# A change to a kernel

A Trainium2 kernel in raw Bass. Each change is traced through the code before it is run; then its result is given, and at the end why.

## The inputs

The reference program's inputs, by name, type and shape:

~~~text
x: float32 [16, 1024, 512]
ctx_1024: float32 [16, 64, 512]
fside_Bx16_0: float32 [16, 16]
L0_xattn_ln1_w: float32 [512]
L0_xattn_ln1_b: float32 [512]
L0_xattn_ln2_w: float32 [512]
L0_xattn_ln2_b: float32 [512]
L0_xattn_Wq: float32 [512, 1024]
L0_xattn_Wkv: float32 [512, 2048]
L0_xattn_Wout: float32 [1024, 512]
L0_ffn_weight: float32 [512, 512]
L0_ffn_aux_weight1: float32 [512, 512]
L0_ffn_aux_weight2: float32 [512, 512]
L0_ffn_bias: float32 [512]
~~~

## The kernel

This version passes the check below. Parts that the changes do not touch are left out, as marked.

~~~python
from contextlib import ExitStack
import numpy as np
import concourse.bass as bass
from concourse import mybir
F32 = mybir.dt.float32
F32R = mybir.dt.float32r
ALU = mybir.AluOpType
ACT = mybir.ActivationFunctionType
AX_X = mybir.AxisListType.X
P = 128
BANK = 512
EPS = 1e-5
B, ROWS, D = 16, 1024, 512
CTX, H, DH = 64, 16, 64
INNER = H * DH
PAIRS = H // 2
DC = D // P
TPB = ROWS // P
T = B * TPB
RING = 4
SCALE = DH ** -0.5
assert DH == CTX == P // 2 and D == BANK and INNER == 2 * BANK and TPB == 8 and TPB % RING == 0
def build(nc, x, x_turned, ctx_rows, fs_cols, ln1_w, ln1_b, ln2_w, ln2_b, wqT, wkv, wout, ffn_wT, aux1T, aux2,
          ffn_bias, ident_in, out):
    kv_scratch = nc.dram_tensor("kv_scratch", (2, PAIRS, P, B, CTX), F32, kind="Internal").ap()
# ... lines 26 to 28 left out
    with ExitStack() as ctx:
        def sb(name, cols, dt=F32):
            return ctx.enter_context(nc.sbuf_tensor(name, [P, cols], dt))
        def sem(name):
            return ctx.enter_context(nc.semaphore(name))
# ... lines 34 to 42 left out
        with nc.sbuf_tensor("stage_more", [P, 4 * D], F32) as stage_more:
# ... lines 44 to 62 left out
        def carve():
            at = [0]
            def take(cols):
                at[0] += cols
                assert at[0] <= 15 * D
                return area[:, at[0] - cols:at[0]]
            return take
# ... lines 70 to 74 left out
        take = carve()
        xr = [take(D) for _ in range(RING)]
        S = [take(INNER) for _ in range(2)]
        xT = [take(D) for _ in range(2)]
# ... lines 79 to 83 left out
        banks = [ctx.enter_context(nc.psum_tensor(f"bank{i}", [P, BANK], F32)) for i in range(8)]
# ... lines 85 to 88 left out
        def at_least(eng, s, n):
            if not isinstance(n, int) or n > 0:
                eng.wait_ge(s, n)
        def passes(eng, ps, pairs, wait_lo=None, last=True):
            n = 0
            for sh, _, mh, ml in pairs:
                for mv in (mh, ml):
                    mm = eng.matmul(ps, sh, mv, start=(n == 0), stop=False)
                    n += 1
            if wait_lo:
                wait_lo()
            for k, (_, sl, mh, _) in enumerate(pairs):
                mm = eng.matmul(ps, sl, mh, start=False, stop=(k == len(pairs) - 1))
            return mm
        RING_W = 5
        stage = stage + [stage_more[:, i * 2 * D:(i + 1) * 2 * D] for i in range(2)]
        wk_v = wkv.rearrange("(k p) (s n) -> s k p n", p=P, s=2)
        pairs_of = lambda w: w.rearrange("(g k p) n -> g p k n", p=P, k=2)
        A1, A2, W = pairs_of(aux1T), pairs_of(aux2), pairs_of(ffn_wT)
        WQ, WO = pairs_of(wqT), pairs_of(wout)
        chunks = []
        for g in range(2):
            chunks += [(A1[g], M_hi, M_lo, g * 1024, None), (A2[g], Wq_hi, Wq_lo, g * 1024, None)]
        chunks += [(W[g], M_hi, M_lo, 2048 + g * 1024, None) for g in range(2)]
        chunks += [(wk_v[0, k], Wo_hi, Wo_lo, k * 1024, None) for k in range(4)]
        WV_FIRST = len(chunks)
        chunks += [(wk_v[1, k], M_hi, M_lo, k * 1024, "w3") for k in range(4)]
        WQ_FIRST = len(chunks)
        chunks += [(WQ[g], Wq_hi, Wq_lo, g * 1024, "w3") for g in range(4)]
        chunks += [(WO[g], Wo_hi, Wo_lo, g * 1024, "k") for g in range(4)]
        CHUNKS = len(chunks)
        turn_bank, prod_ps = banks[0:4], banks[4:8]
        CTX_TILES = B * CTX // P
        pe_steps = [("mix", 0), ("mix", 1), ("turn", 0), ("w3", 0), ("turn", 1), ("w3", 1), ("turn", 2),
                    ("w3", 2), ("turn", 3), ("w3", 3)]
        steps = [("split", 0), ("split", 1), ("stats", 0), ("norm", 0), ("split", 2), ("split", 3), ("stats", 1),
                 ("center", 4), ("center", 5), ("norm", 1), ("split", 4), ("a12", 0), ("a12", 1), ("split", 5),
                 ("a12", 2), ("a12", 3), ("turn", 0), ("load", 3), ("stats", 2), ("norm", 2),
                 ("split", 6), ("split", 7), ("turn", 1), ("load", 4), ("stats", 3), ("norm", 3), ("w3", 0),
                 ("split", 8), ("w3", 1), ("turn", 2), ("load", 5), ("split", 9), ("w3", 2), ("turn", 3), ("load", 6),
                 ("w3", 3), ("stats", 4), ("norm", 4), ("stats", 5), ("norm", 5)]
        beside = {0: [("turn", 4), ("load", 7), ("stats", 6), ("norm", 6)], 1: [("split", 10)],
                  2: [("stats", 7), ("norm", 7), ("split", 11)], 3: [("turn", 5)], 4: [("split", 12)],
                  5: [("turn", 6)], 6: [("turn", 7)], 7: [("split", 13)], 16: [("factors", 0)],
                  22: [("k0", 0)], 27: [("x0", 0)]}
        for g in range(4):
            beside[(8, 9, 11, 13)[g]] = [("fold", g), ("center", WQ_FIRST + g)]
            beside[10 + 2 * g] = [("split", WQ_FIRST + g)] + beside.get(10 + 2 * g, [])
            beside[17 + g] = [("split", WQ_FIRST + 4 + g)]
        for n in range(4 * PAIRS):
            pe_steps += [("kv", n)] + {0: [("turn", 4)], 2: [("turn", 5)], 4: [("turn", 6)], 5: [("turn", 7)]}.get(n, [])
            steps += [("kv", n)] + beside.get(n, [])
        kv_where = lambda n: (n // 16, (n // 8) % 2, n % 8)
        s_const, s_ones, s_ident, s_ln1, s_rows = (sem(n) for n in ("s_const", "s_ones", "s_ident", "s_ln1", "s_rows"))
        s_stage = [sem(f"s_stage{i}") for i in range(RING_W)]
        s_ctx = [sem(f"s_ctx{i}") for i in range(3)]
        CENTERED = {c: n for n, c in enumerate((4, 5, *range(WQ_FIRST, WQ_FIRST + 4)))}
        s_wbn, s_wag, s_wc = sem("s_wbn"), sem("s_wag"), sem("s_wc")
        s_bq, s_fold, s_fac = sem("s_bq"), sem("s_fold"), sem("s_fac")
        s_shi, s_slo = sem("s_shi"), sem("s_slo")
        s_cbn, s_cag, s_cv, s_crs, s_cz, s_czw, s_czb = (sem(n) for n in (
            "s_cbn", "s_cag", "s_cv", "s_crs", "s_cz", "s_czw", "s_czb"))
        s_a12, s_w3, s_turn = ([sem(f"{n}{w}") for w in ("", "_hi", "_lo")] for n in ("s_a12", "s_w3", "s_turn"))
        s_kv, s_kvo = sem("s_kv"), sem("s_kvo")
        s_kvst = [sem(f"s_kvst{i}") for i in range(2)]
        def evacuated(step, i):
            if step == "turn":
                cut = lambda y: y.rearrange("p (k r) -> p k r", k=DC)
                return [cut(y[:, :])[:, :, i * P:(i + 1) * P] for y in (N_hi, N_lo)] + [cut(turn_bank[i % 4][:])]
            hi, lo, col = (Wq_hi, Wq_lo, 2048) if step == "a12" else (W3_hi, W3_lo, 0)
            return [y[:, col + i * D:col + (i + 1) * D] for y in (hi, lo)] + [prod_ps[i][:]]
        sems_of = {"a12": s_a12, "w3": s_w3, "turn": s_turn}
        ctx_t = ctx_rows.rearrange("(n p) d -> n p d", p=P)
        def setup_sp(sp):
            def load_chunk(c):
                at_least(sp, s_slo, c - RING_W + 1)
                dst, src = stage[c % RING_W], chunks[c][0]
                if len(src.shape) == 3:
                    dst = dst.rearrange("p (k n) -> p k n", k=2)
                sp.dma_start(dst, src).then_inc(s_stage[c % RING_W], 16)
            def load_row(row, dst, s):
                sp.dma_start(dst, row.rearrange("(a n) -> a n", a=1).to_broadcast([P, D])).then_inc(s, 16)
            def load_ctx(i):
                sp.dma_start(ctx_in[i % 3], ctx_t[i]).then_inc(s_ctx[i % 3], 16)
            load_chunk(0)
            load_chunk(1)
            load_ctx(0)
            load_chunk(2)
            load_row(ln1_w, ln1_w_row, s_ln1)
            load_row(ln1_b, ln1_b_row, s_ln1)
            load_chunk(3)
            load_ctx(1)
            sp.dma_start(ident[:], ident_in).then_inc(s_ident, 16)
            load_chunk(4)
            for step, i in steps:
                if step == "split" and i + RING_W < CHUNKS:
                    load_chunk(i + RING_W)
                if step == "load":
                    sp.wait_ge(s_turn[0], i - 2)
                    load_ctx(i)
                if step == "split" and i == 0:
                    load_ctx(2)
                if step == "w3" and i == 0:
                    load_row(ln2_w, ln2_w_row, s_rows)
                    load_row(ln2_b, ln2_b_row, s_rows)
                    load_row(ffn_bias, ffn_bias_row[:], s_rows)
                    sp.dma_start(fs[:], fs_cols).then_inc(s_rows, 16)
                if step == "kv":
                    which, half, p = kv_where(i)
                    sp.wait_ge(s_kvo, i + 1)
                    sp.dma_start(kv_scratch[which, p, :, half * 8:half * 8 + 8, :],
                                 kv_out[i % 2].rearrange("p (b j) -> p b j", b=8)).then_inc(s_kvst[i % 2], 16)
                if step == "k0":
                    for q in s_kvst:
                        sp.wait_ge(q, 16 * 8)
                    sp.wait_ge(s_fold, 4)
                    load_k(sp, 0)
                if step == "x0":
                    sp.wait_ge(s_slo, CHUNKS)
                    load_x(sp, 0, 0)
                    load_x(sp, 1, 1)
                    sp.wait_ge(s_bq, 2 * 4)
                    load_xT(sp, 0, 0)
            for q in s_kvst:
                sp.wait_ge(q, 16 * 16)
            load_xT(sp, 1, 1)
            load_v(sp, 0)
        def setup_pool(pool):
            pool.memset(minus_half[:], -0.5).then_inc(s_const, 1)
            pool.wait_ge(s_const, 1)
            for step, i in steps:
                if step == "stats":
                    pool.wait_ge(s_cv, i + 1)
                    at_least(pool, s_cz, i)
                    pool.tensor_tensor(rs1[:], var1[:], minus_half[:], ALU.pow).then_inc(s_crs, 1)
                if step == "norm":
                    z = ctx_in[i % 3]
                    if i == 0:
                        pool.wait_ge(s_ln1, 2 * 16)
                    pool.wait_ge(s_cz, i + 1)
                    pool.tensor_tensor(z, z, ln1_w_row, ALU.mult).then_inc(s_czw, 1)
                    pool.wait_ge(s_czw, i + 1)
                    pool.tensor_tensor(z, z, ln1_b_row, ALU.add).then_inc(s_czb, 1)
                if step == "center":
                    n = CENTERED[i]
                    pool.wait_ge(s_wag, 2 * n + 2)
                    rows = stage[i % RING_W].rearrange("p (k d) -> p k d", k=2)
                    means = mv_w[:].rearrange("p (i k s) -> p i k s", i=2, k=2)[:, n % 2, :, 0:1].to_broadcast([P, 2, D])
                    pool.tensor_tensor(rows, rows, means, ALU.subtract).then_inc(s_wc, 1)
                if step == "k0":
                    pool.wait_ge(s_fac, 3)
                    k_prepare_pool(pool, 0)
                    ku_split_lo(pool, 0)
                if step == "x0":
                    pow1(pool, 0)
        def setup_act(act):
            for step, i in steps:
                if step == "split":
                    _, hi, _, col, gate = chunks[i]
                    if i in CENTERED:
                        act.wait_ge(s_wc, CENTERED[i] + 1)
                    else:
                        act.wait_ge(s_stage[i % RING_W], 16 * (i // RING_W + 1))
                    if gate == "w3":
                        act.wait_ge(s_w3[0], 4)
                    if gate == "k":
                        act.wait_ge(s_kv, 16)
                    act.copy(hi[:, col:col + 1024], stage[i % RING_W]).then_inc(s_shi, 1)
                if step in sems_of:
                    made, to_hi, _ = sems_of[step]
                    hi, _, ps = evacuated(step, i)
                    act.wait_ge(made, i + 1)
                    act.copy(hi, ps).then_inc(to_hi, 1)
                if step == "kv":
                    act.wait_ge(s_kv, i + 1)
                    at_least(act, s_kvst[i % 2], 16 * (i // 2))
                    act.copy(kv_out[i % 2], prod_ps[i % 4][:]).then_inc(s_kvo, 1)
                if step == "k0":
                    k_prepare_act(act, 0)
        def setup_dve(dve):
            dve.memset(zero_col[:], 0.0).then_inc(s_ones, 1)
            for half in range(2):
                dve.memset(half_ones[half][:].bitcast(F32), 0.0).then_inc(s_ones, 1)
            dve.memset(bd[:].bitcast(F32), 0.0).then_inc(s_ones, 1)
            dve.wait_ge(s_ones, 4)
            for half in range(2):
                dve.memset(half_ones[half][half * DH:(half + 1) * DH, :].bitcast(F32), 1.0).then_inc(s_ones, 1)
            for step, i in steps:
                if step == "stats":
                    at_least(dve, s_cz, i)
                    dve.wait_ge(s_ctx[i % 3], 16 * (i // 3 + 1))
                    dve.bn_stats(bn1[:], ctx_in[i % 3]).then_inc(s_cbn, 1)
                    dve.wait_ge(s_cbn, i + 1)
                    dve.bn_aggr(mv1[:], bn1[:]).then_inc(s_cag, 1)
                    dve.wait_ge(s_cag, i + 1)
                    dve.tensor_scalar(var1[:], mv1[:, 1:2], EPS, None, ALU.add).then_inc(s_cv, 1)
                if step == "norm":
                    dve.wait_ge(s_crs, i + 1)
                    dve.tensor_scalar(ctx_in[i % 3], ctx_in[i % 3], mv1[:, 0:1], rs1[:, 0:1],
                                      ALU.subtract, ALU.mult).then_inc(s_cz, 1)
                if step == "split":
                    _, hi, lo, col, _ = chunks[i]
                    src = stage[i % RING_W]
# ... lines 292 to 294 left out
                if step in sems_of:
# ... lines 296 to 298 left out
                    dve.tensor_tensor(lo, ps, hi.bitcast(F32), ALU.subtract).then_inc(to_lo, 1)
                if step == "fold":
                    c = WQ_FIRST + i
                    src = stage[c % RING_W]
                    if i == 0:
# ... lines 304 to 313 left out
                    dve.tensor_tensor(v, v, ln2_w_row.unsqueeze(1).to_broadcast([P, 2, D]), ALU.mult).then_inc(s_fold, 1)
                if step == "center":
                    dve.wait_ge(s_stage[i % RING_W], 16 * (i // RING_W + 1))
                    if i >= WQ_FIRST:
                        dve.wait_ge(s_fold, i - WQ_FIRST + 1)
                    at_least(dve, s_wc, CENTERED[i] - 1)
                    for k in range(2):
# ... lines 321 to 324 left out
                        dve.bn_aggr(mv_w[:, 2 * (n % 4):2 * (n % 4) + 2], bn_w[:]).then_inc(s_wag, 1)
                if step == "factors":
                    dve.tensor_scalar(F_fac[:], fs[:], SCALE, SCALE, ALU.mult, ALU.add).then_inc(s_fac, 1)
                    dve.wait_ge(s_fac, 1)
# ... lines 329 to 332 left out
                    dve.scalar_tensor_tensor(out=U_fac[:], in0=fs[:], scalar=SCALE, in1=U_fac[:],
                                             op0=ALU.mult, op1=ALU.add).then_inc(s_fac, 1)
                if step == "k0":
                    diag_lo(dve, s_kh, s_kp, 0)
                if step == "x0":
                    ln1_stats(dve, 0, 0)
        def setup_pe(pe):
            for step, i in pe_steps:
                if step == "mix":
                    ks = (2 * i, 2 * i + 1)
                    st = lambda y, k: y[:, k * D + m * P:k * D + (m + 1) * P]
                    mo = lambda y, k: y[:, k * D:(k + 1) * D]
                    pe.wait_ge(s_shi, 2 * i + 2)
                    for m in range(4):
                        for k in ks:
                            pe.matmul(prod_ps[m][:], st(M_hi, k), mo(Wq_hi, k), start=(k == 0), stop=False)
                    pe.wait_ge(s_slo, 2 * i + 2)
                    for m in range(4):
                        for k in ks:
                            pe.matmul(prod_ps[m][:], st(M_hi, k), mo(Wq_lo, k), start=False, stop=False)
                            mm = pe.matmul(prod_ps[m][:], st(M_lo, k), mo(Wq_hi, k), start=False, stop=(k == 3))
                        if i == 1:
                            mm.then_inc(s_a12[0], 1)
                if step == "w3":
                    if i == 0:
                        pe.wait_ge(s_slo, 6)
                        pe.wait_ge(s_a12[2], 4)
                    st = lambda y, k: y[:, 2048 + k * D + i * P:2048 + k * D + (i + 1) * P]
                    mo = lambda y, k: y[:, 2048 + k * D:2048 + (k + 1) * D]
                    passes(pe, prod_ps[i][:], [(st(M_hi, k), st(M_lo, k), mo(Wq_hi, k), mo(Wq_lo, k))
                                               for k in range(DC)]).then_inc(s_w3[0], 1)
                if step == "turn":
                    if i == 0:
                        pe.wait_ge(s_ident, 16)
                    at_least(pe, s_turn[2], i - 3)
                    pe.wait_ge(s_czb, i + 1)
                    for k in range(DC):
                        tr = pe.transpose(turn_bank[i % 4][:, k * P:(k + 1) * P], ctx_in[i % 3][:, k * P:(k + 1) * P], ident[:])
                    tr.then_inc(s_turn[0], 1)
                if step == "kv":
                    which, half, p = kv_where(i)
                    if i == 0:
                        pe.wait_ge(s_slo, WV_FIRST)
                    if i == 16:
                        pe.wait_ge(s_slo, WQ_FIRST)
                    if i in (0, 8):
                        pe.wait_ge(s_turn[2], 4 + 4 * half)
                    if i < 4:
                        pe.wait_ge(s_w3[2], i + 1)
                    else:
                        pe.wait_ge(s_kvo, i - 3)
                    w = (M_hi, M_lo) if which else (Wo_hi, Wo_lo)
                    st = lambda y, k: y[:, k * INNER + p * P:k * INNER + (p + 1) * P]
                    mo = lambda y, k: y[:, k * 1024 + half * BANK:k * 1024 + (half + 1) * BANK]
                    passes(pe, prod_ps[i % 4][:], [(st(w[0], k), st(w[1], k), mo(N_hi, k), mo(N_lo, k))
                                                   for k in range(DC)]).then_inc(s_kv, 1)
        two = lambda name: [sem(f"{name}{i}") for i in range(2)]
        s_xin = [sem(f"s_xin{i}") for i in range(RING)]
        s_xout = [sem(f"s_xout{i}") for i in range(RING)]
        s_kin, s_vin = sem("s_kin"), sem("s_vin")
        s_bn1, s_ag1, s_var1, s_rs1 = (sem(n) for n in ("s_bn1", "s_ag1", "s_var1", "s_rs1"))
        s_bn2, s_ag2, s_var2, s_rs2 = (sem(n) for n in ("s_bn2", "s_ag2", "s_var2", "s_rs2"))
        s_xT = two("s_xT")
        s_xTh, s_xTl = sem("s_xTh"), sem("s_xTl")
        s_x2T, s_x2Th, s_x2Tl = sem("s_x2T"), sem("s_x2Th"), sem("s_x2Tl")
        s_sc, s_sb, s_mx, s_sub, s_ex = two("s_sc"), two("s_sb"), two("s_mx"), two("s_sub"), two("s_ex")
        s_sum, s_inv, s_p = two("s_sum"), two("s_inv"), two("s_p")
        s_pT, s_pTh, s_pTl = two("s_pT"), two("s_pTh"), two("s_pTl")
        s_o, s_x2, s_f, s_fb, s_th, s_y = (sem(n) for n in ("s_o", "s_x2", "s_f", "s_fb", "s_th", "s_y"))
        s_m, s_mh, s_mr, s_mq, s_mlg, s_mlv = (sem(n) for n in ("s_m", "s_mh", "s_mr", "s_mq", "s_mlg", "s_mlv"))
        s_n, s_nh, s_nl = sem("s_n"), sem("s_nh"), sem("s_nl")
        s_bi, s_bs = two("s_bi"), sem("s_bs")
        s_ku, s_ks, s_kuh, s_kh, s_kp = (sem(n) for n in ("s_ku", "s_ks", "s_kuh", "s_kh", "s_kp"))
        s_kul = sem("s_kul")
        s_vh, s_vp = sem("s_vh"), sem("s_vp")
        heads = lambda a: a.rearrange("p (h j) -> p h j", j=CTX)
        half_of = lambda a, q: a[:, q * BANK:(q + 1) * BANK]
        H2 = H // 2
        def diag(part, half):
            blocks = bd[half * DH:(half + 1) * DH, :].rearrange("p (q c) -> p q c", c=2 * P)
            return blocks[:, :, part * P + half * CTX:part * P + (half + 1) * CTX]
        def bd_cols(p, part, n=1):
            return bd[:, (2 * p + part) * P:(2 * p + part + n) * P]
        def dense(y, half):
            return y[half * DH:(half + 1) * DH, :].rearrange("p (q j) -> p q j", j=CTX)
        def of_batch(y, b):
            return y[:, bass.ds(b * PAIRS, PAIRS)].unsqueeze(2).to_broadcast([P, PAIRS, CTX])
        def load_x(sp, u, r):
            at_least(sp, s_xout[r], 4 * (u - r) if not isinstance(u, int) else 16 * (u // RING))
            sp.dma_start(xr[r], x_t[bass.ds(u, 1), :, :].rearrange("o p d -> (o p) d")).then_inc(s_xin[r], 16)
        def load_xT(sp, u, r):
            at_least(sp, s_xTl, u - 1)
            sp.dma_start(xT[r], xT_t[bass.ds(u, 1), :, :].rearrange("o p c -> (o p) c")).then_inc(s_xT[r], 16)
        def x_loaded(eng, u, r):
            eng.wait_ge(s_xin[r], 4 * (u - r) + 16)
        def load_kv(sp, which, b, s):
            src = kv_scratch[which].rearrange("q p b j -> b p q j")[bass.ds(b, 1)].rearrange("o p q j -> (o p) q j")
            sp.dma_start(kvf.rearrange("p (q j) -> p q j", j=CTX), src).then_inc(s, 16)
        def load_k(sp, b):
            at_least(sp, s_vp, b)
            load_kv(sp, 0, b, s_kin)
        def load_v(sp, b):
            sp.wait_ge(s_kp, b + 1)
            load_kv(sp, 1, b, s_vin)
        def k_prepare_pool(pool, b):
            pool.wait_ge(s_kin, 16 * b + 16)
            q = lambda a: a.rearrange("p (q j) -> p q j", j=CTX)
            pool.tensor_tensor(q(kus), q(kvf), of_batch(U_fac, b), ALU.mult).then_inc(s_ku, 1)
            pool.wait_ge(s_ku, b + 1)
            pool.tensor_tensor(q(kvf), q(kvf), of_batch(F_fac, b), ALU.mult).then_inc(s_ks, 1)
        def ku_split_lo(pool, b):
            pool.wait_ge(s_kuh, b + 1)
            pool.tensor_tensor(ku_lo[:], kus, ku_hi[:].bitcast(F32), ALU.subtract).then_inc(s_kul, 1)
        def diag_lo(dve, s_hi, s_done, b):
            dve.wait_ge(s_hi, b + 1)
            for half in range(2):
                last = dve.tensor_tensor(diag(1, half), dense(kvf, half), diag(0, half).bitcast(F32), ALU.subtract)
            last.then_inc(s_done, 1)
        def k_prepare_act(act, b):
            at_least(act, s_bi[1], b)
            act.wait_ge(s_ku, b + 1)
            act.copy(ku_hi[:], kus).then_inc(s_kuh, 1)
            at_least(act, s_n, 8 * b)
            act.wait_ge(s_ks, b + 1)
            for half in range(2):
                last = act.copy(diag(0, half), dense(kvf, half))
            last.then_inc(s_kh, 1)
        def v_prepare_act(act, b):
            act.wait_ge(s_vin, 16 * b + 16)
            act.wait_ge(s_m, 16 * b + 16)
            for half in range(2):
                last = act.copy(diag(0, half), dense(kvf, half))
            last.then_inc(s_vh, 1)
        m_where = lambda c: ((c // 2) % 4, 2 * (c // 8) + c % 2)
        in_pairs = lambda a: a.rearrange("p (i n) -> p i n", i=2)
        def m_ps(c, s):
            return fold_ps[c % 4][:].rearrange("p (i s n) -> p i s n", i=2, s=2)[:, :, s, :]
        def m_part(y, c, dt=F32R):
            dc, g = m_where(c)
            col = dc * INNER + g * 2 * P
            return in_pairs(y[:, col:col + 2 * P].bitcast(dt))
        def m_bank_read(pe, b8, c):
            if c % 2:
                pe.wait_ge(s_mlv, b8 + c // 2 + 1)
            else:
                pe.wait_ge(s_mr, 2 * b8 + c + 1)
                pe.wait_ge(s_mq, b8 + c // 2 + 1)
        def fold_m_pe(pe, b8, cs, free=lambda c: None):
            for c in cs:
                if c == 0:
                    pe.wait_ge(s_kp, b8 // 8 + 1)
                if c < 4:
                    free(c)
                else:
                    m_bank_read(pe, b8, c - 4)
                dc, g = m_where(c)
# ... lines 489 to 495 left out
        def bias_pe(pe, b8):
            pe.wait_ge(s_kul, b8 // 8 + 1)
            for half in range(2):
                pe.matmul(bias_ps[half][:], half_ones[half][:], ku_hi[:], start=True, stop=False)
                pe.matmul(bias_ps[half][:], half_ones[half][:], ku_lo[:], start=False, stop=True).then_inc(s_bi[half], 1)
        def m_act(act, b8, cs):
            for c in cs:
                act.wait_ge(s_m, 2 * b8 + c + 1)
                if c % 2 == 0:
                    k = c // 2
                    if k >= 2:
                        act.wait_ge(s_mlg, b8 + k - 1)
                    act.copy(in_pairs(m_cross[k % 2]), m_ps(c, 1)).then_inc(s_mq, 1)
                act.copy(m_part(M_hi, c), m_ps(c, 0)).then_inc(s_mh, 1)
        def m_dve(dve, b8, cs):
            for c in cs:
                k = c // 2
                rest = in_pairs((m_rest_v if c % 2 else m_rest_g)[k % 2])
                if c == 1:
                    dve.wait_ge(s_kul, b8 // 8 + 1)
                if k >= 2:
                    dve.wait_ge(s_mlv if c % 2 else s_mlg, b8 + k - 1)
                dve.wait_ge(s_mh, 2 * b8 + c + 1)
                dve.tensor_tensor(rest, m_ps(c, 0), m_part(M_hi, c, F32), ALU.subtract).then_inc(s_mr, 1)
                if c % 2:
                    dve.wait_ge(s_mr, 2 * b8 + c + 1)
                    dve.tensor_tensor(m_part(M_lo, c), m_ps(c, 1), rest, ALU.add).then_inc(s_mlv, 1)
        def m_pool(pool, b8, ks):
            for k in ks:
                pool.wait_ge(s_mr, 2 * b8 + 2 * k + 1)
                pool.wait_ge(s_mq, b8 + k + 1)
                pool.tensor_tensor(m_part(M_lo, 2 * k), in_pairs(m_rest_g[k % 2]), in_pairs(m_cross[k % 2]),
                                   ALU.add).then_inc(s_mlg, 1)
        def fold_n_pe(pe, b8, ps, free):
            pe.wait_ge(s_vp, b8 // 8 + 1)
            for p in ps:
                if p < 4:
                    free(p)
                else:
                    pe.wait_ge(s_nl, b8 + p - 3)
                mo = lambda y: y[:, p * D:(p + 1) * D]
                passes(pe, fold_ps[p % 4][:], [(bd_cols(p, 0), bd_cols(p, 1), mo(Wo_hi), mo(Wo_lo))]).then_inc(s_n, 1)
        def fold_hi(act, b8, cs, produced, done, dst):
            for c in cs:
                act.wait_ge(produced, b8 + c + 1)
                act.copy(dst(c), fold_ps[c % 4][:]).then_inc(done, 1)
        def fold_lo(dve, b8, cs, produced, done, hi, lo):
            for c in cs:
                dve.wait_ge(produced, b8 + c + 1)
                dve.tensor_tensor(lo(c), fold_ps[c % 4][:], hi(c).bitcast(F32), ALU.subtract).then_inc(done, 1)
        def bias_copy(dve, b8):
            for half in range(2):
                dve.wait_ge(s_bi[half], b8 // 8 + 1)
                last = dve.tensor_copy(bias.rearrange("p (q s j) -> p q s j", s=2, j=CTX)[:, :, half, :],
                                       bias_ps[half][:].rearrange("p (q j) -> p q j", j=CTX))
            last.then_inc(s_bs, 1)
        n_cols = lambda y, c: y[:, c * D:(c + 1) * D]
        N_fold = (s_nh, s_nl, lambda c: n_cols(N_hi, c), lambda c: n_cols(N_lo, c))
        def layernorm_stats(dve, src, bn, mv, var, s_bn_, s_ag_, s_var_, s_rs_, u, mul, add, between=None):
            dve.bn_stats(bn[:], src).then_inc(s_bn_, 1)
            dve.wait_ge(s_bn_, u + 1)
            if between:
                between()
            dve.bn_aggr(mv[:], bn[:]).then_inc(s_ag_, 1)
            dve.wait_ge(s_ag_, u + 1)
            at_least(dve, s_rs_, u)
            dve.tensor_scalar(var[:], mv[:, 1:2], mul, add, ALU.mult, ALU.add).then_inc(s_var_, 1)
        def turn(pe, ps, src, s):
            for k in range(4):
                tr = pe.transpose(ps[:, k * P:(k + 1) * P], src[:, k * P:(k + 1) * P], ident[:])
            tr.then_inc(s, 1)
        def ln1_stats(dve, u, r, between=None):
            x_loaded(dve, u, r)
            layernorm_stats(dve, xr[r], bn1, mv1, var1, s_bn1, s_ag1, s_var1, s_rs1, u, 1.0 + EPS,
                            EPS * EPS, between)
        def pow1(pool, u):
            pool.wait_ge(s_var1, u + 1)
            at_least(pool, s_sb[1], u)
            pool.tensor_tensor(rs1[:], var1[:], minus_half[:], ALU.pow).then_inc(s_rs1, 1)
        def xT_split_hi(act, u, r):
            act.wait_ge(s_xT[r], 8 * (u - r) + 16)
            at_least(act, s_sc[1], u)
            act.copy(xT_hi[:], xT[r]).then_inc(s_xTh, 1)
        def xT_split_lo(dve, u, r):
            dve.wait_ge(s_xTh, u + 1)
            at_least(dve, s_sc[1], u)
            dve.tensor_tensor(xT_lo[:], xT[r], xT_hi[:].bitcast(F32), ALU.subtract).then_inc(s_xTl, 1)
        def parts(t, m):
            known = isinstance(t, int)
            return dict(scores=not known or t < T, following=not known or t + 1 < T,
                        attn=not known or 1 <= t <= T, chain=not known or t >= 2,
                        fold_m=m == 7 and (not known or t + 1 < T), fold_n=m == 0 and (not known or t < T),
                        more=not known or t + TPB < T)
        def ended(t, m):
            back = [2]
            if isinstance(t, int):
                back = [] if t < 2 or t == T else [2] if t < T else [3, 2]
            return [(t - k, (m - k) % RING) for k in back]
        def slot_sp(sp, t, m):
            has = parts(t, m)
            if has["more"] and m == 2:
                load_k(sp, (t + 6) // 8)
            if has["chain"]:
                sp.wait_ge(s_y, t - 1)
                r = (m - 2) % RING
                sp.dma_start(out_t[bass.ds(t - 2, 1), :, :].rearrange("o p d -> (o p) d"), xr[r]).then_inc(s_xout[r], 16)
            if not isinstance(t, int) or t + 2 < T:
                load_xT(sp, t + 2, m % 2)
                load_x(sp, t + 2, (m + 2) % RING)
            if has["more"] and m == 5:
                load_v(sp, (t + 3) // 8)
        def slot_pe(pe, t, m):
            has = parts(t, m)
            first = isinstance(t, int) and t == 0
            attn_first = isinstance(t, int) and t == T
            def turn_x2():
                pe.wait_ge(s_x2, t - 1)
                at_least(pe, s_x2Tl, t - 2)
                turn(pe, x2T_ps, xr[(m - 2) % RING], s_x2T)
            if has["scores"]:
                pe.wait_ge(s_xTh, t + 1)
                for q in range(2):
# ... lines 618 to 628 left out
                    passes(pe, S_ps[q][:], [(st(xT_hi, k), st(xT_lo, k), mo(M_hi, k), mo(M_lo, k)) for k in range(DC)],
                           (lambda: pe.wait_ge(s_xTl, t + 1)) if q == 0 else None).then_inc(s_sc[q], 1)
            def chain():
                pe.wait_ge(s_x2Th, t - 1)
                at_least(pe, s_fb, t - 2)
                st = lambda y, k: y[:, k * P:(k + 1) * P]
                mo = lambda y, k: y[:, k * D:(k + 1) * D]
                def before_lo():
                    if has["fold_m"]:
                        fold_m_pe(pe, t + 1, (0, 1), lambda c: pe.wait_ge(s_sb[c], t + 1))
                    pe.wait_ge(s_x2Tl, t - 1)
                passes(pe, F_ps[:], [(st(x2T_hi, k), st(x2T_lo, k), mo(W3_hi, k), mo(W3_lo, k)) for k in range(DC)],
                       before_lo).then_inc(s_f, 1)
            if has["chain"] and not has["scores"] and not attn_first:
                turn_x2()
            if has["fold_m"]:
                pe.wait_ge(s_x2, t - 1)
                bias_pe(pe, t + 1)
            if has["attn"]:
                if m == 1:
                    pe.wait_ge(s_nl, t + 7)
                for q in range(2):
                    pe.wait_ge(s_p[q], t)
                    at_least(pe, s_pTl[q], t - 1)
                    turn(pe, pT_ps[q], half_of(S[(m - 1) % 2], q), s_pT[q])
            if has["chain"] and not attn_first:
                chain()
            if has["attn"]:
                at_least(pe, s_x2, t - 1)
            if first:
                fold_n_pe(pe, t, range(4), lambda c: pe.wait_ge(s_sb[c], t + 1) if c < 2 else None)
            for quarter in range(4):
                if has["fold_m"]:
                    fold_m_pe(pe, t + 1, ((2, 3, 4), (5, 6, 7), (8, 9, 10, 11), (12, 13, 14, 15))[quarter],
                              lambda c: pe.wait_ge(s_pTl[c - 2], t))
# ... lines 664 to 677 left out
            if has["fold_n"]:
                fold_n_pe(pe, t, range(4 * first, 8), lambda c: pe.wait_ge(s_sb[c], t + 1) if c < 2 else None)
            if has["chain"] and attn_first:
                turn_x2()
                chain()
        def slot_act(act, t, m):
            has = parts(t, m)
            first = isinstance(t, int) and t == 0
            attn_first = isinstance(t, int) and t == T
            def exp(q):
                act.wait_ge(s_sub[q], t + 1)
                s = half_of(S[m % 2], q)
                act.activation(s, s, ACT.Exp).then_inc(s_ex[q], 1)
            def x2T_hi_part():
                act.wait_ge(s_x2T, t - 1)
                at_least(act, s_f, t - 2)
                act.copy(x2T_hi[:], x2T_ps[:]).then_inc(s_x2Th, 1)
            if has["chain"] and not attn_first:
                x2T_hi_part()
            if has["attn"]:
# ... lines 698 to 701 left out
            if has["chain"] and attn_first:
                x2T_hi_part()
            if has["scores"]:
                exp(0)
                if has["following"]:
                    xT_split_hi(act, t + 1, (m + 1) % 2)
                if first:
                    fold_hi(act, t, range(4), s_n, s_nh, N_fold[2])
                exp(1)
            if has["fold_n"] and not first:
                v_prepare_act(act, t // 8)
            if has["more"] and m == 4:
                k_prepare_act(act, (t + 4) // 8)
            if has["fold_m"]:
                m_act(act, t + 1, range(10))
            for u, _ in ended(t, m):
                act.wait_ge(s_fb, u + 1)
                act.activation(hid, hid, ACT.Tanh).then_inc(s_th, 1)
            if has["fold_m"]:
                m_act(act, t + 1, range(10, 16))
            if has["fold_n"]:
                fold_hi(act, t, range(4 * first, 8), s_n, s_nh, N_fold[2])
        def slot_dve(dve, t, m):
            has = parts(t, m)
            first = isinstance(t, int) and t == 0
            r2 = (m - 2) % RING
            attn_first = isinstance(t, int) and t == T
            def x2T_lo_part():
                dve.wait_ge(s_x2Th, t - 1)
                at_least(dve, s_f, t - 2)
                dve.tensor_tensor(x2T_lo[:], x2T_ps[:], x2T_hi[:].bitcast(F32), ALU.subtract).then_inc(s_x2Tl, 1)
            def pT_lo_part():
                at_least(dve, s_o, t - 1)
                for q in range(2):
                    dve.wait_ge(s_pTh[q], t)
                    dve.tensor_tensor(half_of(pT_lo, q), pT_ps[q][:], half_of(pT_hi, q).bitcast(F32),
                                      ALU.subtract).then_inc(s_pTl[q], 1)
            def add_bias(u):
                dve.wait_ge(s_f, u + 1)
                at_least(dve, s_y, u)
                dve.wait_ge(s_rs2, u + 1)
                dve.scalar_tensor_tensor(out=hid, in0=F_ps[:], scalar=rs2[:, 0:1], in1=ffn_bias_row[:],
                                         op0=ALU.mult, op1=ALU.add).then_inc(s_fb, 1)
            def read_scores(q):
                dve.wait_ge(s_sc[q], t + 1)
                at_least(dve, s_pT[q], t - 1)
                if m == 0 and q == 0:
                    dve.wait_ge(s_bs, t // 8 + 1)
                    dve.wait_ge(s_mlg, t + 8)
                dve.wait_ge(s_rs1, t + 1)
                dve.scalar_tensor_tensor(out=half_of(S[m % 2], q), in0=S_ps[q][:], scalar=rs1[:, 0:1],
                                         in1=half_of(bias, q), op0=ALU.mult, op1=ALU.add).then_inc(s_sb[q], 1)
            def maximum(q):
                dve.wait_ge(s_sb[q], t + 1)
                dve.tensor_reduce(row_max[m % 2][:, q * H2:(q + 1) * H2], heads(half_of(S[m % 2], q)), AX_X,
                                  ALU.max).then_inc(s_mx[q], 1)
            if has["chain"]:
                dve.wait_ge(s_o, t - 1)
                dve.tensor_tensor(xr[r2], O_ps[:], xr[r2], ALU.add).then_inc(s_x2, 1)
                if attn_first:
                    pT_lo_part()
                dve.wait_ge(s_x2, t - 1)
                layernorm_stats(dve, xr[r2], bn2, mv2, var2, s_bn2, s_ag2, s_var2, s_rs2, t - 2, 1.0, EPS,
                                (lambda: read_scores(0)) if has["scores"] else None)
            elif has["scores"]:
                read_scores(0)
            if has["scores"]:
                maximum(0)
            if has["scores"]:
                read_scores(1)
            for u, _ in ended(t, m)[:-1]:
                add_bias(u)
            if has["chain"] and not attn_first:
                x2T_lo_part()
            if first:
                fold_lo(dve, t, range(2), *N_fold)
            if has["scores"]:
                maximum(1)
            if has["attn"] and not attn_first:
                pT_lo_part()
            if has["chain"] and attn_first:
                x2T_lo_part()
            if has["following"]:
                ln1_stats(dve, t + 1, (m + 1) % RING, lambda: xT_split_lo(dve, t + 1, (m + 1) % 2))
            if has["fold_n"] and not first:
                diag_lo(dve, s_vh, s_vp, t // 8)
            if has["fold_n"] and first:
                fold_lo(dve, t, range(2, 8), *N_fold)
            if has["fold_m"]:
                bias_copy(dve, t + 1)
                m_dve(dve, t + 1, range(2))
            if has["scores"]:
                for q in range(2):
                    hs = slice(q * H2, (q + 1) * H2)
                    dve.wait_ge(s_ex[q], t + 1)
                    dve.tensor_reduce(row_sum[m % 2][:, hs], heads(half_of(S[m % 2], q)), AX_X, ALU.add).then_inc(s_sum[q], 1)
                    if has["fold_m"]:
                        m_dve(dve, t + 1, range(2 + 2 * q, 4 + 2 * q))
                    dve.wait_ge(s_sum[q], t + 1)
                    dve.reciprocal(row_inv[m % 2][:, hs], row_sum[m % 2][:, hs]).then_inc(s_inv[q], 1)
            for u, _ in ended(t, m)[-1:]:
                add_bias(u)
            if has["more"] and m == 4:
                diag_lo(dve, s_kh, s_kp, (t + 4) // 8)
            if has["fold_m"]:
                m_dve(dve, t + 1, range(6, 16))
            if has["fold_n"] and not first:
                fold_lo(dve, t, range(8), *N_fold)
        def slot_pool(pool, t, m):
            has = parts(t, m)
            def by_head(q, row, op, s_wait, s_done):
                s = heads(half_of(S[m % 2], q))
                pool.wait_ge(s_wait[q], t + 1)
                pool.tensor_tensor(s, s, row[m % 2][:, q * H2:(q + 1) * H2].unsqueeze(2).to_broadcast([P, H2, CTX]),
                                   op).then_inc(s_done[q], 1)
            if has["chain"]:
                pool.wait_ge(s_var2, t - 1)
                at_least(pool, s_fb, t - 2)
                pool.tensor_tensor(rs2[:], var2[:], minus_half[:], ALU.pow).then_inc(s_rs2, 1)
            if has["scores"]:
                by_head(0, row_max, ALU.subtract, s_mx, s_sub)
            if has["scores"]:
                by_head(1, row_max, ALU.subtract, s_mx, s_sub)
            if has["following"]:
                pow1(pool, t + 1)
            if has["fold_m"]:
                m_pool(pool, t + 1, range(1))
            if has["scores"]:
                by_head(0, row_inv, ALU.mult, s_inv, s_p)
            if has["fold_m"]:
                m_pool(pool, t + 1, range(1, 3))
            if has["scores"]:
                by_head(1, row_inv, ALU.mult, s_inv, s_p)
            if has["fold_m"]:
                m_pool(pool, t + 1, range(3, 5))
            for u, r2 in ended(t, m):
                pool.wait_ge(s_th, u + 1)
                pool.tensor_tensor(xr[r2], xr[r2], hid, ALU.add).then_inc(s_y, 1)
            if has["fold_m"]:
                m_pool(pool, t + 1, range(5, 8))
            if has["more"] and m == 3:
                k_prepare_pool(pool, (t + 5) // 8)
            if has["more"] and m == 4:
                ku_split_lo(pool, (t + 4) // 8)
        def run(eng, slot):
            for t in range(2):
                slot(eng, t, t)
            with eng.Fori(0, B - 1) as b:
                for j in range(2, TPB + 2):
                    slot(eng, b * TPB + j, j % TPB)
            for t in range(T - 6, T + 2):
                slot(eng, t, t % TPB)
        with nc.Block() as block:
            @block.sync
            def _(sp):
                setup_sp(sp)
                run(sp, slot_sp)
                for r in range(RING):
                    sp.wait_ge(s_xout[r], 16 * (T // RING))
            @block.tensor
            def _(pe):
                setup_pe(pe)
                pe.wait_ge(s_slo, CHUNKS)
                fold_m_pe(pe, 0, range(16))
                pe.wait_ge(s_kvo, 4 * PAIRS)
                bias_pe(pe, 0)
                run(pe, slot_pe)
            @block.scalar
            def _(act):
                setup_act(act)
                xT_split_hi(act, 0, 0)
                m_act(act, 0, range(16))
                v_prepare_act(act, 0)
                run(act, slot_act)
            @block.vector
            def _(dve):
                setup_dve(dve)
                xT_split_lo(dve, 0, 0)
                m_dve(dve, 0, range(16))
                bias_copy(dve, 0)
                diag_lo(dve, s_vh, s_vp, 0)
                run(dve, slot_dve)
            @block.gpsimd
            def _(pool):
                setup_pool(pool)
                m_pool(pool, 0, range(8))
                run(pool, slot_pool)
def kernel(x, ctx_1024, fside_Bx16_0, L0_xattn_ln1_w, L0_xattn_ln1_b, L0_xattn_ln2_w, L0_xattn_ln2_b,
# ... lines 890 to 912 left out
    args = [nc.dram_tensor(f"{name}_dram", a.shape, mybir.dt.from_np(a.dtype), kind="ExternalInput").ap()
            for name, a in arrays.items()]
    out = nc.dram_tensor("y_dram", (B, ROWS, D), F32, kind="ExternalOutput").ap()
# ... lines 916 to 919 left out
~~~

## The check

Each version is built for the chip and then run in the instruction-level simulator with its race detector on. The run must end, and the outputs must be finite and agree with the reference within bounds. A version can fail by a data race, a semaphore race, a deadlock, NaN or inf, wrong values, a read of memory that it has not written, or a refusal by the build. The simulator fills memory that was never written with NaN and refuses most reads of bytes that still belong to an earlier tile.

## Change 1, to the kernel above

~~~diff
--- before.py
+++ after.py
@@ -119,26 +119,26 @@
         CHUNKS = len(chunks)
         turn_bank, prod_ps = banks[0:4], banks[4:8]
         CTX_TILES = B * CTX // P
-        pe_steps = [("mix", 0), ("mix", 1), ("turn", 0), ("w3", 0), ("turn", 1), ("w3", 1), ("turn", 2),
-                    ("w3", 2), ("turn", 3), ("w3", 3)]
-        steps = [("split", 0), ("split", 1), ("stats", 0), ("norm", 0), ("split", 2), ("split", 3), ("stats", 1),
-                 ("center", 4), ("center", 5), ("norm", 1), ("split", 4), ("a12", 0), ("a12", 1), ("split", 5),
-                 ("a12", 2), ("a12", 3), ("turn", 0), ("load", 3), ("stats", 2), ("norm", 2),
-                 ("split", 6), ("split", 7), ("turn", 1), ("load", 4), ("stats", 3), ("norm", 3), ("w3", 0),
-                 ("split", 8), ("w3", 1), ("turn", 2), ("load", 5), ("split", 9), ("w3", 2), ("turn", 3), ("load", 6),
-                 ("w3", 3), ("stats", 4), ("norm", 4), ("stats", 5), ("norm", 5)]
-        beside = {0: [("turn", 4), ("load", 7), ("stats", 6), ("norm", 6)], 1: [("split", 10)],
-                  2: [("stats", 7), ("norm", 7), ("split", 11)], 3: [("turn", 5)], 4: [("split", 12)],
-                  5: [("turn", 6)], 6: [("turn", 7)], 7: [("split", 13)], 16: [("factors", 0)],
-                  22: [("k0", 0)], 27: [("x0", 0)]}
+        pe_steps = [("mix", 0), ("mix", 1), ("turn", 0), ("w3", 0), ("w3", 1), ("turn", 1),
+                    ("w3", 2), ("turn", 2), ("w3", 3), ("turn", 3)]
+        steps = [("split", 0), ("split", 1), ("stats", 0), ("norm", 0), ("split", 2), ("split", 3),
+                 ("center", 4), ("center", 5), ("split", 4), ("a12", 0), ("a12", 1), ("split", 5),
+                 ("a12", 2), ("a12", 3), ("turn", 0), ("load", 3), ("stats", 1), ("norm", 1), ("split", 6),
+                 ("stats", 2), ("norm", 2), ("w3", 0), ("split", 7), ("w3", 1), ("turn", 1), ("load", 4),
+                 ("stats", 3), ("norm", 3), ("split", 8), ("w3", 2), ("turn", 2), ("load", 5), ("split", 9),
+                 ("w3", 3), ("turn", 3), ("load", 6), ("stats", 4), ("norm", 4)]
+        beside = {0: [("split", 10), ("stats", 5), ("norm", 5)], 1: [("split", 11)],
+                  2: [("turn", 4), ("load", 7), ("stats", 6), ("norm", 6)], 3: [("split", 12)],
+                  4: [("turn", 5), ("stats", 7), ("norm", 7)], 5: [("split", 13)], 6: [("turn", 6)], 8: [("turn", 7)],
+                  18: [("factors", 0)], 21: [("k0", 0)], 29: [("x0", 0)]}
         for g in range(4):
-            beside[(8, 9, 11, 13)[g]] = [("fold", g), ("center", WQ_FIRST + g)]
-            beside[10 + 2 * g] = [("split", WQ_FIRST + g)] + beside.get(10 + 2 * g, [])
-            beside[17 + g] = [("split", WQ_FIRST + 4 + g)]
+            beside[(9, 10, 12, 14)[g]] = [("fold", g), ("center", WQ_FIRST + g)]
+            beside[11 + 2 * g] = [("split", WQ_FIRST + g)]
+            beside[25 + g] = [("split", WQ_FIRST + 4 + g)]
         for n in range(4 * PAIRS):
-            pe_steps += [("kv", n)] + {0: [("turn", 4)], 2: [("turn", 5)], 4: [("turn", 6)], 5: [("turn", 7)]}.get(n, [])
+            pe_steps += [("kv", n)] + ([("turn", 4 + n // 2)] if n in (1, 3, 5, 7) else [])
             steps += [("kv", n)] + beside.get(n, [])
-        kv_where = lambda n: (n // 16, (n // 8) % 2, n % 8)
+        kv_where = lambda n: ((n // 8) % 2, n // 16, n % 8)
         s_const, s_ones, s_ident, s_ln1, s_rows = (sem(n) for n in ("s_const", "s_ones", "s_ident", "s_ln1", "s_rows"))
         s_stage = [sem(f"s_stage{i}") for i in range(RING_W)]
         s_ctx = [sem(f"s_ctx{i}") for i in range(3)]
@@ -200,7 +200,7 @@
                                  kv_out[i % 2].rearrange("p (b j) -> p b j", b=8)).then_inc(s_kvst[i % 2], 16)
                 if step == "k0":
                     for q in s_kvst:
-                        sp.wait_ge(q, 16 * 8)
+                        sp.wait_ge(q, 16 * 4)
                     sp.wait_ge(s_fold, 4)
                     load_k(sp, 0)
                 if step == "x0":
@@ -252,7 +252,7 @@
                     if gate == "w3":
                         act.wait_ge(s_w3[0], 4)
                     if gate == "k":
-                        act.wait_ge(s_kv, 16)
+                        act.wait_ge(s_kv, 24)
                     act.copy(hi[:, col:col + 1024], stage[i % RING_W]).then_inc(s_shi, 1)
                 if step in sems_of:
                     made, to_hi, _ = sems_of[step]
@@ -373,9 +373,9 @@
                     which, half, p = kv_where(i)
                     if i == 0:
                         pe.wait_ge(s_slo, WV_FIRST)
-                    if i == 16:
+                    if i == 8:
                         pe.wait_ge(s_slo, WQ_FIRST)
-                    if i in (0, 8):
+                    if i in (0, 16):
                         pe.wait_ge(s_turn[2], 4 + 4 * half)
                     if i < 4:
                         pe.wait_ge(s_w3[2], i + 1)
@@ -730,6 +730,8 @@
                 dve.wait_ge(s_x2Th, t - 1)
                 at_least(dve, s_f, t - 2)
                 dve.tensor_tensor(x2T_lo[:], x2T_ps[:], x2T_hi[:].bitcast(F32), ALU.subtract).then_inc(s_x2Tl, 1)
+            def next_tile():
+                ln1_stats(dve, t + 1, (m + 1) % RING, lambda: xT_split_lo(dve, t + 1, (m + 1) % 2))
             def pT_lo_part():
                 at_least(dve, s_o, t - 1)
                 for q in range(2):
@@ -781,12 +783,15 @@
                 pT_lo_part()
             if has["chain"] and attn_first:
                 x2T_lo_part()
-            if has["following"]:
-                ln1_stats(dve, t + 1, (m + 1) % RING, lambda: xT_split_lo(dve, t + 1, (m + 1) % 2))
+            if has["following"] and not has["fold_m"] and not first:
+                next_tile()
             if has["fold_n"] and not first:
                 diag_lo(dve, s_vh, s_vp, t // 8)
             if has["fold_n"] and first:
-                fold_lo(dve, t, range(2, 8), *N_fold)
+                fold_lo(dve, t, range(2, 4), *N_fold)
+                xT_split_lo(dve, 1, 1)
+                fold_lo(dve, t, range(4, 8), *N_fold)
+                ln1_stats(dve, 1, 1)
             if has["fold_m"]:
                 bias_copy(dve, t + 1)
                 m_dve(dve, t + 1, range(2))
@@ -804,7 +809,9 @@
             if has["more"] and m == 4:
                 diag_lo(dve, s_kh, s_kp, (t + 4) // 8)
             if has["fold_m"]:
-                m_dve(dve, t + 1, range(6, 16))
+                m_dve(dve, t + 1, range(6, 10))
+                next_tile()
+                m_dve(dve, t + 1, range(10, 16))
             if has["fold_n"] and not first:
                 fold_lo(dve, t, range(8), *N_fold)
         def slot_pool(pool, t, m):
@@ -822,7 +829,7 @@
                 by_head(0, row_max, ALU.subtract, s_mx, s_sub)
             if has["scores"]:
                 by_head(1, row_max, ALU.subtract, s_mx, s_sub)
-            if has["following"]:
+            if has["following"] and not has["fold_m"]:
                 pow1(pool, t + 1)
             if has["fold_m"]:
                 m_pool(pool, t + 1, range(1))
@@ -834,6 +841,7 @@
                 by_head(1, row_inv, ALU.mult, s_inv, s_p)
             if has["fold_m"]:
                 m_pool(pool, t + 1, range(3, 5))
+                pow1(pool, t + 1)
             for u, r2 in ended(t, m):
                 pool.wait_ge(s_th, u + 1)
                 pool.tensor_tensor(xr[r2], xr[r2], hid, ALU.add).then_inc(s_y, 1)
~~~

### Trace

1. The hunks in order.
   - `pe_steps`, `steps` and `beside` are reordered. This touches the `ctx_in` ring of 3, stage ring of 5, `turn_bank`, `prod_ps` and setup semaphores.
   - `kv_where` swaps which and half: K half 0 (n 0–7), V half 0 (8–15), K half 1 (16–23), V half 1 (24–31).
   - `k0` waits 16*4 on each `s_kvst` instead of 16*8.
   - Gate "k" waits `s_kv` 24 instead of 16.
   - PE waits `WQ_FIRST` at kv 8 and the turned half at 0 and 16.
   - `next_tile` is defined in `slot_dve`. Slot 0 gets `xT_split_lo(dve, 1, 1)` between folds and `ln1_stats(dve, 1, 1)` after them. The fold_m slot runs `next_tile` between `m_dve` 6–9 and 10–15.
   - Pool's `pow1(pool, t + 1)` moves after `m_pool` 3–4 in the fold_m slot.

2. Chunk numbers: A1/A2 are 0–3, W 4–5, K 6–9, V 10–13, WQ 14–17, WO 18–21. So `WV_FIRST` = 10, `WQ_FIRST` = 14, `CHUNKS` = 22. Splits appear once each and ascend: 0–9 before kv, 10–13 after kv 0, 1, 3, 5, 14–17 after kv 11, 13, 15, 17, and 18–21 after kv 25–28. The loop assignments to `beside` use keys 9, 10, 12, 14, then 11, 13, 15, 17, then 25–28. None collides with 0–6, 8, 18, 21 or 29, so dropping `beside.get` loses nothing.

3. Stage ring. SP loads chunk i+5 at split i behind `at_least(sp, s_slo, c - RING_W + 1)`, hence after split i. Chunk 14 is issued at split 9, so fold 0 and center 14 (after kv 9) find `s_stage[4]` at 48 from chunks 4, 9, 14. Chunks 15, 16, 17 come at splits 10, 11, 12 (kv 0, 1, 3), ahead of centers at 10, 12, 14. Centers precede splits 14–17. No load waits on a later list entry.

4. Context ring. `load 3` needs `s_turn[0]` ≥ 1, and so on to `load 7` ≥ 5; each stands after its turn. Stats 3 follows load 3, stats 4 follows load 4, and stats 7 (after kv 4) follows load 7 (after kv 2). PE turn 1 needs `s_czb` ≥ 2, and norm 1 now follows turn 0's evacuation, which needs only norm 0. Turn 5 after kv 3 needs norm 5, listed after kv 0; turn 7 after kv 7 needs norm 7, listed after kv 4. A pow on Pool never waits on a later norm, since stats/norm pairs are adjacent. This part is acyclic.

5. Can PE and ACT lock around kv? ACT runs kv 2 before turn 4's evacuation, while PE runs turn 4 before kv 2. Turn 4 needs `at_least(pe, s_turn[2], i - 3)` = 1, long met. kv 4 needs `s_kvo` 1 and stands behind turn 5, which needs norm 5 only. kv 8 needs `s_slo` 14: split 13 is after kv 5 on ACT, and DVE has no kv step. ACT's kv 8 then gets `s_kv` 9, and turn 7's evacuation follows. kv 16 needs `s_turn[2]` 8; turn 7 is evacuated after kv 8. All advance.

6. Weights and operands. K reads Wo until kv 23 in the new order, so `act.wait_ge(s_kv, 24)` covers the overwrite by chunks 18–21. V reads M from chunks 10–13, complete at `s_slo` 14 before kv 8. Those writes wait `s_w3[0]` 4, after all mix and w3 reads of M. The moving columns at `half * BANK` are turns 0–3 for half 0 and 4–7 for half 1, matching waits 4 and 8. Turns 4–7 write only columns 512–1023 per k while half 0 reads 0–511.

7. Does 16*4 suffice for `load_k(sp, 0)`? Batch 0 of K is written by kv 0–7, four DMAs per parity, so 64 each. The Trainium skill on DMA warns that DMAs sharing a semaphore can fill one another's counts. Here ACT waits `s_kvst[i % 2]` ≥ 16*(i//2) before filling `kv_out[i % 2]`, and SP's DMA i waits that copy. One DMA per semaphore is in flight, so 64 means kv 0–7 landed. K DMAs of kv 20–23 may overlap the load, but they write batches 8–15 while the read takes batch 0: disjoint bytes. The final `16 * 16` waits still stand before any slot loads batch 1.

8. Splits 18–21 used to precede `k0`; now they follow it. Could `k0` overwrite stage bytes through an alias? The allocation lines are left out. Formerly SP's `k0` waited only `s_kvst` and `s_fold`, not `s_slo`; Pool waited `s_fac`, raised before split 18; ACT had no wait on DVE's low splits. None of these ordered the `kvf`, `kus` and `ku_hi` writes after DVE's reads of stage, so an overlap would already have been an unordered access there. `bd` is memset at the start and cannot share live staging. `x0`, which fills the carved x buffers, keeps `sp.wait_ge(s_slo, CHUNKS)` and stands after split 21. Factors at 18 precede Pool's `s_fac` wait at 21.

9. Slot 0 on DVE: `fold_lo` 2–3, `xT_split_lo(1)`, `fold_lo` 4–7, `ln1_stats(1)`. The split waits `s_xTh` 2 and `s_sc[1]` 1; ACT gives the former after `exp(0)`, before its folds. `fold_lo` 4 waits `s_nh` 5; ACT reaches it after `exp(1)`, whose maximum is already issued. PE's fold 4 waits `s_nl` 1, already produced. Pool blocks in `pow1(1)` meanwhile, but its inverse multiplications need DVE sums that come later anyway. `ln1_stats` waits `s_rs1` 1 and `s_xin[1]` 16; nobody needs `s_var1` 2 earlier. `xT_lo` still has exactly one writer per tile.

10. fold_m slot, t = 7: DVE c = 6 needs `s_mlg` 2 and c = 8 needs 3 beyond b8; Pool's k = 0–2 provide these before `pow1`. Pool k = 3, 4 need `s_mr` for c = 6 and c = 8, both before `next_tile`. `next_tile` needs `s_xTh` 9, `s_sc[1]` 8, `s_rs1` 8 and x of tile 8, all independent of the later M work. Then `pow1` gets `s_var1` 9. DVE c = 10 and 12 need `s_mlg` 4 and 5 from k = 3, 4. c = 14 needs 6 from k = 5, which waits c = 10 and the tanh. ACT's tanh waits `s_fb`, raised by `add_bias` before c = 6, and follows `m_act` c ≤ 9, whose `s_mlg` 3 comes early. No cycle appears.

11. Last trips: the loop's final fold_m slot is t = 119. At t = 127, fold_m and following are both false, so no tile is skipped or computed twice. For other slots the condition reproduces the old call and Pool order.

12. Do early users lose an order they had? Scores for t+1 wait `s_xTl` t+2, and `read_scores` waits `s_rs1` t+2. SP's reload of that xT slot waits `s_xTl` as well. `pow1` overwrites `rs1` only after `s_sb[1]` t+1. `xT_lo` is overwritten after `s_sc[1]` t+1. The moved producers are later in DVE order, and their consumers name them directly.

13. Hidden parts of `fold_m_pe`, `slot_pe`, `slot_act` and the fold step in `setup_dve` are not guessed at. No printed fault remains. The riskiest new access is batch 0's K load while K half 1 is still being stored; `sp.wait_ge(q, 16 * 4)` together with ACT's per-parity wait closes it for the bytes read. The remaining doubt lies in omitted allocation and PE lines. The forecast is that the check will pass.

Verdict before the run: it passes the check (chance of passing: 85 in 100).

### Result

The version passed the check.

## Why change 1 passed

A near version deadlocked:

~~~text
DeadlockException: Deadlock detected!
simulate(): machine quiescent with 7 timeline(s) still parked — deadlock:
  Core 0: DVE waits for PL, PL waits for DVE.
  The program has branches, so an instruction said to be still to come may never run.
  Core 0: DVE is stuck at I-4246 (RegisterAlu, just before kernel.py:519): s_mlg (Sem198) is 8 and must be >= 9. PL I-5076 (TensorTensor, kernel.py:527) would add 1, but comes 4 instructions after I-5068, where PL is stuck; 7 more instructions would add to it.
[cut]
~~~

From that version to this one:

~~~diff
--- before.py
+++ after.py
@@ -830,5 +830,5 @@
             if has["scores"]:
                 by_head(1, row_max, ALU.subtract, s_mx, s_sub)
-            if has["following"]:
+            if has["following"] and not has["fold_m"]:
                 pow1(pool, t + 1)
             if has["fold_m"]:
@@ -842,4 +842,5 @@
             if has["fold_m"]:
                 m_pool(pool, t + 1, range(3, 5))
+                pow1(pool, t + 1)
             for u, r2 in ended(t, m):
                 pool.wait_ge(s_th, u + 1)
~~~

The place most easily broken is the fold_m slot. `next_tile()` now runs on DVE after `m_dve(dve, t + 1, range(6, 10))`, and it alone makes the `s_var1` count that Pool's `pow1(pool, t + 1)` waits for.

At t = 7, b8 is 8. DVE's c = 4 (k = 2) waits `s_mlg` for b8 + k - 1 = 9, one increment from Pool's `m_pool` k = 0. If `pow1` stands before `m_pool(pool, t + 1, range(1))`, Pool waits for `s_var1` 9, which DVE supplies only after c = 9. That is a cycle.

The near version has this order. Its message says `s_mlg` is 8 and must be >= 9, and that PL I-5076, 4 instructions after the stuck I-5068, would add 1. The 7 further increments match k = 1 to 7. The message does not print the semaphore at I-5068; it is likely `pow1`'s `s_var1` wait.

`if has["following"] and not has["fold_m"]:` removes the early call, and `pow1` after `m_pool` 3–4 restores it. By then k = 0–4 have been issued. DVE reaches `next_tile` needing `s_mlg` offsets up to 3, and of DVE's M work k = 3 and 4 need only c = 6 and 8. The rule, that in-order queues must not wait on each other's later work, comes from the code and the message.

On a chip. No chip run of this version is shown, and a pass in the simulator leaves that open.

The trace in hindsight. The forecast was right. Step 10 decided it: its counts for c = 6 to 14 and k = 0 to 5 recompute correctly, and it places `pow1` after the increments DVE needs. It does not list c = 4, whose wait of 9 is where the near version stopped.

Step 5 is false in "needs norm 5 only": turn 5 also waits `at_least(pe, s_turn[2], i - 3)`, which is 2; turns 0–3 are evacuated before kv 0 is listed, so no stall follows. Step 4 is false in the same way where it says that turn 0's evacuation "needs only norm 0": turn 0 also waits `s_ident` 16 and stands behind mix 1 on PE, which waits `s_slo` 4; the `ident` load is issued before the list and splits 0–3 are listed earlier, so no stall follows there either.

Step 8 rested on left-out allocation lines, including the guess about `bd`. The pass settles, for the simulator, its aliasing doubt and the hidden PE lines of step 13.

To carry over. When a producer is moved later on one in-order queue, check whether its consumer on another queue now stands ahead of increments that the producer's queue needs first; here `pow1` had to move behind `m_pool` work along with `next_tile`.
